# Cross-attention followed by layers of windowed self-attention and gated feed-forward

A Trainium2 kernel in raw Bass, and a series of changes to it. Each change is traced through the code, then its result is given.

The kernel adds a cross-attention result to `x_sb`, then runs `DEPTH` layers of windowed attention and gated feed-forward on the tokens, in tiles of 128. Cross-attention runs as `UNITS` units of `NG` groups, in which the tensor engine turns and weighs score groups while the scalar and vector engines move them; the last unit also starts tiles 0 and 1 of the first layer. The main loop then steps through `N_UNITS` tiles, with the q, k and v projections, the transposes around them and the feed-forward sums sharing two PSUM "front" banks through `enter_front`. Each engine has its own instruction stream, and counted semaphores order them: a producer raises a count with `then_inc`, and a consumer waits with `wait_ge`. Weights arrive on the sync queue, partly behind waits such as `pads_set`, which guards the padded last block of `w2_sb`.

## The inputs

The reference program's inputs, by name, type and shape:

~~~text
x: float32 [1, 1024, 128]
ctx_1024: float32 [1, 6404, 128]
L0_xattn_Wk: float32 [128, 128]
L0_xattn_Wv: float32 [128, 128]
L0_xattn_bv: float32 [128]
L0_xattn_Wq: float32 [128, 128]
L0_xattn_bq: float32 [128]
L0_xattn_Wo: float32 [128, 128]
L0_xattn_bo: float32 [128]
L0_ffn_wqkv: float32 [2, 128, 1536]
L0_ffn_q_scale: float32 [2, 64]
L0_ffn_k_scale: float32 [2, 64]
L0_ffn_wo: float32 [2, 512, 128]
L0_ffn_ln_g: float32 [2, 128]
L0_ffn_ln_b: float32 [2, 128]
L0_ffn_w1: float32 [2, 128, 682]
L0_ffn_b1: float32 [2, 682]
L0_ffn_w2: float32 [2, 341, 128]
L0_ffn_b2: float32 [2, 128]
~~~

## The kernel

This version passes the check below. Parts that the changes do not touch are left out, as marked.

~~~python
from contextlib import ExitStack
import numpy as np
import concourse.bass as bass
from concourse import mybir
ALU = mybir.AluOpType
ACT = mybir.ActivationFunctionType
AX_X = mybir.AxisListType.X
F32 = mybir.dt.float32
F32R = mybir.dt.float32r
P = 128
MASKED = -1e30
class Shapes:
    def __init__(self, x, ctx, w1):
        _, self.n, self.d = x.shape
        _, self.keys, _ = ctx.shape
        self.tiles = self.n // P
        self.ktiles = self.keys // P
        self.tail = self.keys - self.ktiles * P
        self.hid = w1.shape[2] // 2
def shape_constants(n, heads_dim, window):
    half = np.arange(0, heads_dim, 2, dtype=np.float32)
    inv_freq = (1.0 / 10000.0 ** (half / np.float32(heads_dim))).astype(np.float32)
# ... lines 23 to 45 left out
def xattn_ffn_kernel(nc, x, ctx_1024, Wk, Wv, bv, Wq, bq, Wo, bo,
# ... lines 47 to 49 left out
    D = sh.d
    NT, KT, TAIL, NKEYS = sh.tiles, sh.ktiles, sh.tail, sh.keys
    DEPTH = wqkv.shape[0]
    INNER = wqkv.shape[2] // 3
    HD = q_scale.shape[1]
    H = INNER // HD
    HID = sh.hid
    WIN = HD
    SCALE = float(1.0 / np.sqrt(np.float32(D)))
    QK_SCALE = 8.0
    EPS = 1e-5
    PAIRS = NT // 2
    HALVES = 2
    UNITS = PAIRS * HALVES
    HK = KT // HALVES
    half0 = [h * HK * P for h in range(HALVES)]
    hkeys = [HK * P, HK * P + TAIL]
    CH = 4
    CB = HK * P // (2 * CH)
    chunks = [[(c * 2 * CB, CB, CB + (TAIL if h == HALVES - 1 and c == CH - 1 else 0)) for c in range(CH)]
              for h in range(HALVES)]
    G = 2
    NG = (HK + G) // G
    SC_STEP = {g: g for g in range(2 * CH)}
# ... lines 74 to 84 left out
    at = {e: i for i, e in enumerate(ring)}
    def merges_at(u):
        if u == UNITS - 1:
            return PAIRS - 1
        return u // HALVES - 1 if u and u % HALVES == 0 else None
    T_CT = 4
    N_CT = (KT + T_CT) // T_CT
    FIRST_CT = -(-hkeys[0] // (T_CT * P))
# ... lines 93 to 102 left out
    RING = 4
    N_UNITS = DEPTH * NT
    GT = 4
    NG_F = NT // GT
    NBLK = (HID + P - 1) // P
    VS = 4
    blk = [(b * P, min(P, HID - b * P)) for b in range(NBLK)]
    HID_PAD = blk[-1][1] // 32 * 32
    B2_ROW = -(-blk[-1][1] // 32) * 32
    assert B2_ROW < P
    with ExitStack() as ctx:
        def sem(name):
            return ctx.enter_context(nc.semaphore(name))
        def sb(name, shape, dt=F32, stack=ctx):
            return stack.enter_context(nc.sbuf_tensor(name, shape, dt))
        psum = ctx.enter_context(nc.psum_tensor("psum", [P, 8, 512], F32))
        x_sb = sb("x_sb", [P, NT, D])
        y_sb = [sb(f"y{l}", [P, NT, D]) for l in range(DEPTH)]
        mat = sb("mat", [P, 3, P])
        ident, down, edge = mat[:, 0, :], mat[:, 1, :], mat[:, 2, :]
        stats = sb("stats", [P, NT, 6])
        mv = sb("mv", [P, NT, 2])
        rstd = sb("rstd", [P, NT, 1])
        minus_half = sb("minus_half", [P, 2 * H])
        warm = sb("warm", [1, 1])
        first = ExitStack()
        with first:
            a = lambda name, shape, dt=F32: sb(name, shape, dt, first)
            keyT = a("keyT", [P, 2, NKEYS], F32R)
            qh = a("qh", [P, 2, NT * P], F32R)
            qT = a("qT", [P, NT * P])
            w4 = a("w4", [P, 4, D])
            S0 = a("S0", [P, 2, hkeys[-1]])
            EARLY = 4 * (2 * NKEYS + 3 * NT * P + 4 * D + 2 * hkeys[-1])
# ... lines 137 to 139 left out
            LATE = EARLY + 4 * (2 * (KT + 1) * D + 2 * hkeys[-1] + RING * G * 4 * P)
# ... lines 141 to 163 left out
        def f(name, shape, dt=F32):
            taken_bytes[0] += 4 * int(np.prod(shape[1:]))
            return sb(name, shape, dt, second)
# ... lines 167 to 215 left out
        LOADS = 5
# ... lines 217 to 257 left out
        FFN_LOADS = 2 + DEPTH * (3 * NBLK + 2)
        G_LOADS = 3 * DEPTH
        @block.sync
        def _(sp):
            sp.dma_start(x_sb[:, :, :], x_tok).then_inc(ld_x, 16)
            sp.dma_start(ident, mats[:, 0, :]).then_inc(ld_m, 16)
            def load_context(i):
                sp.dma_start(raw[:, i * piece:(i + 1) * piece, :],
                             ctx_whole[:, i * piece:(i + 1) * piece, :]).then_inc(ld_c[i], 16)
            def load_weight(i, w):
                sp.dma_start(w4[:, i, :], w).then_inc(ld_w, 16)
            load_context(0)
            load_weight(3, Wo)
            load_weight(0, Wq)
            load_weight(1, Wk)
            sp.dma_start(bqc[:, :], bq.rearrange("(p a) -> p a", a=1)).then_inc(ld_bq, 16)
            load_weight(2, Wv)
            load_context(1)
            sp.dma_start(bvc[:, :], bv.rearrange("(p a) -> p a", a=1)).then_inc(ld_b, 16)
            sp.dma_start(bob[:, :], bo.rearrange("(a d) -> a d", a=1).broadcast_to([P, D])).then_inc(ld_b, 16)
            for i in range(2, LOADS):
                load_context(i)
            sp.dma_start(rawt[0:TAIL, :], ctx_1024[0, KT * P:NKEYS, :]).then_inc(ld_t, 16)
            sp.dma_start(mat[:, 1:3, :], mats[:, 1:3, :]).then_inc(ld_s, 16)
            sp.wait_ge(scores_ready, UNITS * 2 * CH)
            sp.dma_start(wqkv_sb[:, :, :], wqkv.rearrange("l p n -> p l n")).then_inc(ld_qkv, 16)
            for l in range(DEPTH):
                sp.dma_start(rotl[:, l, :, :, :, :],
                             rot_tab.rearrange("p t (c k d) -> p t c k d", c=2, k=2)).then_inc(ld_g, 16)
                for i, s in enumerate((q_scale, k_scale)):
                    sp.dma_start(sc_b[:, i, l, :], s[l:l + 1, :].broadcast_to([P, HD])).then_inc(ld_g, 16)
            sp.dma_start(mask[:, :, :], mask_tab).then_inc(ld_k, 16)
            sp.wait_ge(pv_done, UNITS * NG)
            sp.dma_start(wo_sb[:, :, :, :], wo.rearrange("l (c p) n -> p l c n", p=P)).then_inc(ld_wo, 16)
            sp.dma_start(wbsb[:, :, :], w1.rearrange("l p n -> p l n")).then_inc(ld_f, 16)
            for l in range(DEPTH):
                for b, (c0, w) in enumerate(blk):
                    if b == NBLK - 1:
                        sp.wait_ge(pads_set, 1)
                    sp.dma_start(w2_sb[0:w, l, b, :], w2[l, c0:c0 + w, :]).then_inc(ld_f, 16)
                    for k in range(2):
                        sp.dma_start(b1c[0:w, l, k, b:b + 1],
                                     b1[l, k * HID + c0:k * HID + c0 + w].rearrange("(p a) -> p a", a=1)).then_inc(ld_f, 16)
                sp.dma_start(lnc[:, 0, l:l + 1], ln_g[l, :].rearrange("(p a) -> p a", a=1)).then_inc(ld_f, 16)
                sp.dma_start(lnc[:, 1, l:l + 1], ln_b[l, :].rearrange("(p a) -> p a", a=1)).then_inc(ld_f, 16)
            sp.dma_start(w2_sb[B2_ROW:B2_ROW + 1, :, NBLK - 1, :], b2.rearrange("(a l) d -> a l d", a=1)).then_inc(ld_f, 16)
            for n in range(N_UNITS):
                sp.wait_ge(f_v_moved, n + 1)
                if n >= VS:
                    sp.wait_ge(a_o, 2 * (n - VS + 2))
                sp.dma_start(v_prev[:, n % VS, :], v_sb[WIN:2 * WIN, n % VS, :]).then_inc(f_vp[n % VS], 16)
            for g in range(NT // GT):
                sp.wait_ge(x_out, g + 1)
                sp.dma_start(out_tok[:, g * GT:(g + 1) * GT, :], x_sb[:, g * GT:(g + 1) * GT, :]).then_inc(stored, 16)
            sp.wait_ge(stored, 16 * (NT // GT))
        def three(pe, o, lh, ll, rh, rl):
            pe.matmul(o, lh, rh, start=True, stop=False)
            pe.matmul(o, lh, rl, start=False, stop=False)
            return pe.matmul(o, ll, rh, start=False, stop=True)
        def cross_tensor(pe):
# ... lines 318 to 334 left out
            def query(b):
                pe.wait_ge(x_moved, b + 1)
                pe.wait_ge(pre_act, 2)
                pe.matmul(psum[:, b, :], wqk, qT[:, b * 512:(b + 1) * 512], start=True, stop=True).then_inc(q_made, 1)
            pe.wait_ge(ld_m, 16)
            turn_context(0)
# ... lines 341 to 343 left out
            pe.matmul(psum[:, 0, D:2 * D], w4[:, 0, :], w4[:, 1, :], start=True, stop=True)
            pe.matmul(psum[:, 0, 2 * D:2 * D + 1], w4[:, 1, :], bqc[:, :], start=True, stop=True).then_inc(pre_pe, 1)
            turn_x(0)
            pe.wait_ge(pre_act, 1)
            pe.wait_ge(bvr_ready, 1)
            pe.matmul(psum[:, 1, 0:D], w4[:, 2, :], woT, start=True, stop=True)
            pe.matmul(psum[:, 1, D:2 * D], bvr[:, :], woT, start=True, stop=True).then_inc(pre_pe, 1)
            turn_context(1)
            query(0)
# ... lines 353 to 387 left out
            def weigh(u, g):
                h = u % HALVES
                if g == 0 and u:
                    pe.wait_ge(acc_read, u)
                i = at["T", u, g]
                pe.wait_ge(ring_done, i + 1)
                slot = (u * NG + g) % RING
                for s, (c0, rows, t) in enumerate(group(h, g)):
                    if u < HALVES:
                        pe.wait_ge(vl_ready, t // piece + 1)
                    start, stop = g == 0 and s == 0, g == NG - 1 and s == len(group(h, g)) - 1
                    pe.matmul(psum[:, 6, :], vals[0:rows, 0, t, :],
                              turned[0:rows, slot, s, :, :].rearrange("p a b -> p (a b)"), start=start, stop=stop)
                    m = pe.matmul(psum[:, 7, 0:256], vals[0:rows, 1, t, :], turned[0:rows, slot, s, 0, :],
                                  start=start, stop=stop)
                m.then_inc(pv_done, 1)
# ... lines 404 to 415 left out
            pe.wait_ge(ct_low, N_CT)
            for u in range(UNITS):
                for g in range(NG):
                    turn(u, g)
                    if u and g == 3:
                        output(u - 1)
                    if g in SC_STEP and u + 1 < UNITS:
                        scores(u + 1, *divmod(SC_STEP[g], CH))
                    if u == UNITS - 1:
                        if g == 2:
                            pe.wait_ge(scores_moved, UNITS * 2 * CH)
                            turn_y(pe, 0)
                        if g == 4:
                            project(pe, 0)
                        if g == 5:
                            turn_y(pe, 1)
                        if g == 9:
                            project(pe, 1)
                    if g >= 2:
                        weigh(u, g - 2)
                weigh(u, NG - 2)
                if u == UNITS - 1:
                    turn_qk(pe, 0)
                weigh(u, NG - 1)
        def last_output(pe):
            pe.wait_ge(acc_read, UNITS)
            for j in range(2):
                m = pe.matmul(psum[:, 6, j * P:(j + 1) * P], uT[:, j * P:(j + 1) * P], wvo[:, :], start=True, stop=True)
            m.then_inc(last_made, 1)
        def place(n):
            return divmod(n, NT)
        def is_unit(n):
            return 0 <= n < N_UNITS
        def group_from(n, lag):
            m = n - lag
            return m // GT - 1 if m > 0 and m % GT == 0 and m // GT - 1 < DEPTH * NG_F else None
        LAST_STEP = N_UNITS + 3
# ... lines 453 to 472 left out
        def front_bank(kind, n):
            return fat[kind, n] % 2
        def enter_front(pe, kind, n):
            i = fat[kind, n]
            if i >= 2:
                before, m = front[i - 2]
                pe.wait_ge(taken[before], m + 1)
            return psum[:, i % 2, :]
        def turn_y(pe, n):
            l, t = place(n)
            if l == 0:
                pe.wait_ge(y0_ready, t // 2 + 1)
            else:
                pe.wait_ge(m_y, (l - 1) * NG_F + t // GT + 1)
            b = enter_front(pe, "yT", n)
            pe.transpose(b[:, 0:P], y_sb[l][:, t, :], ident).then_inc(f_yT, 1)
        def project(pe, n):
            l, t = place(n)
            if n == 0:
                pe.wait_ge(ld_qkv, 16)
            pe.wait_ge(f_hT, n + 1)
            h = hT[l][:, WIN + t * P:WIN + (t + 1) * P]
            for i, (kind, made) in enumerate((("q", f_q), ("k", f_k), ("v", f_v))):
                b = enter_front(pe, kind, n)
                pe.matmul(b[:, 0:INNER], h, wqkv_sb[:, l, i * INNER:(i + 1) * INNER], start=True, stop=True)\
                  .then_inc(made, 1)
        def turn_qk(pe, n):
            pe.wait_ge(f_rsum, n + 1)
            b = enter_front(pe, "qT", n)
            for a_ in range(H // 2):
                m = pe.transpose(b[:, a_ * P:(a_ + 1) * P],
                                 ra[:, n % 2, 0, 2 * a_:2 * a_ + 2, :].rearrange("p h d -> p (h d)"), ident)
            m.then_inc(f_qT, 1)
            pe.wait_ge(f_kn, n + 1)
            b = enter_front(pe, "kT", n)
            for a_ in range(H // 2):
                m = pe.transpose(b[:, a_ * P:(a_ + 1) * P],
                                 kn[:, 2 * a_:2 * a_ + 2, :].rearrange("p h d -> p (h d)"), ident)
            m.then_inc(f_kT, 1)
        def moved_b(i):
            return sum(k // 2 % NT > 0 for k in range(i + 1))
        def att_scores(pe, n, hg):
            l, t = place(n)
            pe.wait_ge(f_qT_moved, n + 1)
            pe.wait_ge(f_kT_moved, n + 1)
            if n == 0 and hg == 0:
                pe.wait_ge(const_ready, 2)
                pe.wait_ge(ends_set, 1)
            if n:
                pe.wait_ge(a_tA, 2 * (n - 1) + hg + 1)
                if moved_b(2 * (n - 1) + hg):
                    pe.wait_ge(a_tB, moved_b(2 * (n - 1) + hg))
            for b in range(2):
                pe.matmul(psum[:, 2 + 2 * hg + b, 0:2 * (WIN + P)].rearrange("p (h k) -> p h k", h=2), ident_r[:, :],
                          mask_r[:, min(t, 1), :].unsqueeze(1).broadcast_to([P, 2, WIN + P]), start=True, stop=False)
            for e in range(2):
                pr = 2 * hg + e
                for b in range(2):
                    rows = slice(b * HD, (b + 1) * HD)
                    m = pe.matmul(psum[:, 2 + 2 * hg + b, e * (WIN + P):(e + 1) * (WIN + P)], qTh[rows, n % 2, pr, :],
                                  kTh[rows, pr, t * P:t * P + WIN + P], start=False, stop=(e == 1))
            m.then_inc(a_s, 1)
        def att_turn(pe, n, hg):
            l, t = place(n)
            pe.wait_ge(a_p, 2 * n + hg + 1)
            for e in range(H // 2):
                m = pe.transpose(psum[:, 2 + 2 * hg, e * P:(e + 1) * P], prob[:, hg, e, WIN:WIN + P], ident)
            m.then_inc(a_t, 1)
            if t:
                for e in range(H // 2):
                    m = pe.transpose(psum[0:WIN, 3 + 2 * hg, e * WIN:(e + 1) * WIN], prob[0:WIN, hg, e, 0:WIN],
                                     ident[0:WIN, 0:WIN])
                m.then_inc(a_tb, 1)
        def att_weigh(pe, n, hg):
# ... lines 547 to 555 left out
            elif hg == 0:
                pe.wait_ge(accb_ready, UNITS)
            for e in range(H // 2):
                hd = hg * (H // 2) + e
# ... lines 560 to 606 left out
        def hidden(pe, k):
# ... lines 608 to 611 left out
            pe.wait_ge(a_y1, min(done, (k + 1) * GT + 1))
            for i, (kind, b) in enumerate(wborder):
                if i >= 2:
                    pe.wait_ge(m_gelu if kind else m_mid, k * NBLK + b)
                c0, w = blk[b]
                pe.matmul(psum[0:w, 6 + i % 2, :], wbsb[:, l, kind * HID + c0:kind * HID + c0 + w],
                          h2T[:, :], start=True, stop=True).then_inc(m_w1, 1)
        def feed_out(pe, k):
            l = k // NG_F
            bank = enter_front(pe, "w2", k)
            pe.wait_ge(m_mid, (k + 1) * NBLK)
            for s in range(GT):
                for b, (c0, w) in enumerate(blk):
                    rows = w if b < NBLK - 1 else B2_ROW + 1
                    m = pe.matmul(bank[:, s * D:(s + 1) * D], mid[0:rows, b, s * P:(s + 1) * P], w2_sb[0:rows, l, b, :],
                                  start=(b == 0), stop=(b == NBLK - 1), skip_group_check=True)
            m.then_inc(m_w2, 1)
        @block.tensor
        def _(pe):
            cross_tensor(pe)
            for n in range(0, LAST_STEP):
                feed = group_from(n, 2) is not None
                if is_unit(n):
                    att_scores(pe, n, 0)
                if is_unit(n + 2) and not feed:
                    turn_y(pe, n + 2)
                if is_unit(n):
                    att_scores(pe, n, 1)
                if feed:
                    hidden(pe, group_from(n, 2))
                    feed_out(pe, group_from(n, 2))
                if n == 0:
                    last_output(pe)
                if is_unit(n - 1):
                    turn_o(pe, n - 1)
                if is_unit(n + 2) and not feed:
                    project(pe, n + 2)
                if is_unit(n):
                    att_turn(pe, n, 0)
                if is_unit(n + 2) and feed:
                    turn_y(pe, n + 2)
                if is_unit(n + 1):
                    turn_qk(pe, n + 1)
                if is_unit(n):
                    att_turn(pe, n, 1)
                if is_unit(n + 2) and feed:
                    project(pe, n + 2)
                if group_from(n, 1) is not None:
                    turn_hn(pe, group_from(n, 1))
                if is_unit(n - 1):
                    out_proj(pe, n - 1)
                if is_unit(n):
                    att_weigh(pe, n, 0)
                    att_weigh(pe, n, 1)
                if group_from(n, 0) is not None:
                    shift(pe, group_from(n, 0))
        @block.scalar
        def _(act):
            def context_high(i):
                c0, w = 512 * i, min(512, NKEYS - 512 * i)
                act.wait_ge(ct_ready, i + 1)
                act.copy(keyT[:, 0, c0:c0 + w], psum[:, 4 + i % 4, 0:w]).then_inc(ct_high, 1)
            def move_x(b):
                act.wait_ge(x_turned, b + 1)
# ... lines 676 to 735 left out
            def alphas(p):
                act.wait_ge(alpha_in, p + 1)
                act.activation(al[:, :, :], al[:, :, :], ACT.Exp).then_inc(alpha_ready, 1)
            def key_move(n):
                act.wait_ge(f_k, n + 1)
                if n:
                    act.wait_ge(f_rab, n)
                act.copy(qk[:, 1, :, :], psum[:, front_bank("k", n), :].rearrange("p (h d) -> p h d", h=H))\
                   .then_inc(f_k_moved, 1)
            def squares(n):
                act.wait_ge(f_q_moved, n + 1)
                act.wait_ge(f_k_moved, n + 1)
                if n:
                    act.wait_ge(f_ss, n)
                act.activation(sq[:, :, :], qk[:, :, :, :].rearrange("p k h d -> p (k h) d"), ACT.Square).then_inc(f_sq, 1)
            def qk_turned(n):
                l, t = place(n)
                act.wait_ge(f_qT, n + 1)
                if n >= 2:
                    act.wait_ge(a_s, 2 * (n - 1))
                act.copy(qTh[:, n % 2, :, :], psum[:, front_bank("qT", n), :].rearrange("p (a t) -> p a t", t=P))\
                   .then_inc(f_qT_moved, 1)
                act.wait_ge(f_kT, n + 1)
                if n >= NT:
                    act.wait_ge(a_s, 2 * min(n - NT + 2, NT))
                c = WIN + t * P
                act.copy(kTh[:, :, c:c + P], psum[:, front_bank("kT", n), :].rearrange("p (a t) -> p a t", t=P))\
                   .then_inc(f_kT_moved, 1)
# ... lines 764 to 790 left out
            def shifted(k):
                act.wait_ge(m_sh, k + 1)
                if k:
                    act.wait_ge(m_hn, k)
                act.copy(h2[:, :, HD:D], psum[:, front_bank("shift", k), 0:GT * HD].rearrange("p (s d) -> p s d", d=HD))\
                   .then_inc(m_h2, 1)
            def hn_turned(k):
                l = k // NG_F
                act.wait_ge(m_hT, k + 1)
                if k:
                    act.wait_ge(m_w1, 2 * NBLK * k)
                act.activation(h2T[:, :], psum[:, front_bank("hn", k), :], ACT.Identity, bias=lnc[:, 1, l:l + 1],
                               scale=lnc[:, 0, l:l + 1]).then_inc(m_h2T, 1)
            def gates(k):
                l = k // NG_F
                act.activation(warm[:, :], minus_half[0:1, 0:1], ACT.Gelu)
                if k:
                    act.wait_ge(m_mid, k * NBLK)
                for b, (c0, w) in enumerate(blk):
                    act.wait_ge(m_w1, 2 * NBLK * k + 2 * b + 1)
                    act.activation(gl[0:w, b, :], psum[0:w, 6, :], ACT.Gelu,
                                   bias=b1c[0:w, l, 1, b:b + 1]).then_inc(m_gelu, 1)
            for j, c in exp_steps.values():
                expo(0, j, c)
            for u in range(UNITS):
                for g in range(NG):
                    high(u, g)
                    if g in exp_late:
                        expo(u, *exp_late[g])
                    if g in exp_steps and u + 1 < UNITS:
                        expo(u + 1, *exp_steps[g])
                    if g == 4 and merges_at(u) is not None:
                        alphas(merges_at(u))
                    if u == UNITS - 1:
                        if g == 4:
                            key_move(0)
                        if g == 5:
                            squares(0)
                        if g == 9:
                            key_move(1)
                        if g == 10:
                            squares(1)
                        if g == 12:
                            qk_turned(0)
                acc_b(u)
            for n in range(0, LAST_STEP):
                feed = group_from(n, 2) is not None
                if feed:
                    gates(group_from(n, 2))
                if is_unit(n):
                    probs(n, 0)
# ... lines 842 to 861 left out
        def _(pool):
            pool.memset(minus_half[:, :], -0.5).then_inc(half_set, 1)
            pool.wait_ge(half_set, 1)
            def powers(i, tiles):
                pool.wait_ge(var_ready, i + 1)
                pool.tensor_tensor(rstd[:, tiles, 0], rstd[:, tiles, 0], minus_half[:, tiles], ALU.pow).then_inc(rstd_ready, 1)
            powers(0, norm_parts[0])
            powers(1, norm_parts[1])
# ... lines 870 to 879 left out
            pool.tensor_copy(mask_r[:, :, :], mask[:, :, :]).then_inc(const_ready, 1)
            pool.tensor_copy(ident_r[:, :], ident).then_inc(const_ready, 1)
            pool.wait_ge(ld_g, 16 * G_LOADS)
            hh = HD // 2
            for l in range(DEPTH):
# ... lines 885 to 891 left out
                m.then_inc(rot_ready, 1)
            def rotate(n):
                pool.wait_ge(f_rab, n + 1)
                pool.tensor_tensor(ra[:, n % 2, :, :, :], ra[:, n % 2, :, :, :], rb[:, :, :, :], ALU.add).then_inc(f_rsum, 1)
                pool.wait_ge(f_ss, n + 1)
                if n >= 2:
                    pool.wait_ge(f_kn, n - 1)
                pool.tensor_tensor(rinv[:, n % 2, :], ss[:, :], minus_half[:, :], ALU.pow).then_inc(f_rinv, 1)
            def left_half(k):
                l, g = divmod(k, NG_F)
                pool.wait_ge(a_y1, (k + 1) * GT)
                if k:
                    pool.wait_ge(m_hn, k)
                pool.tensor_copy(h2[:, :, 0:HD], y1[l][:, g * GT:(g + 1) * GT, 0:HD]).then_inc(m_left, 1)
                pool.wait_ge(m_var, k + 1)
                pool.tensor_tensor(frs[:, :], fve[:, :], minus_half[:, 0:GT], ALU.pow).then_inc(m_rs, 1)
            for n in range(-2, LAST_STEP):
                if is_unit(n + 2):
                    rotate(n + 2)
                if n == 1:
                    powers(3, norm_parts[3])
                if group_from(n, 0) is not None:
                    left_half(group_from(n, 0))
        @block.vector
        def _(dve):
            links = [0]
            def link(ins):
                links[0] += 1
                ins.then_inc(dve_link, 1)
                dve.wait_ge(dve_link, links[0])
            def channel_sums(ts):
                for t in ts:
                    m = dve.bn_stats(stats[:, t, :], x_sb[:, t, :])
                return m
            def norm_stats(i, sums=True):
                ts = range(NT)[norm_parts[i]]
                if sums:
                    link(channel_sums(ts))
                for t in ts:
                    m = dve.bn_aggr(mv[:, t, :], stats[:, t, :])
                link(m)
                dve.tensor_scalar(rstd[:, norm_parts[i], :], mv[:, norm_parts[i], 1:2], EPS, None, ALU.add)\
                   .then_inc(var_ready, 1)
            def normalise(i, ts=None):
                dve.wait_ge(rstd_ready, i + 1)
                for t in range(NT)[norm_parts[i]] if ts is None else ts:
                    m = dve.tensor_scalar(y_sb[0][:, t, :], x_sb[:, t, :], mv[:, t, 0:1], rstd[:, t, 0:1],
                                          ALU.subtract, ALU.mult)
                return m
# ... lines 941 to 954 left out
            dve.tensor_copy(bvr[:, :], bvc[:, 0:1].broadcast_to([P, P])).then_inc(bvr_ready, 1)
            normalise(0).then_inc(xn_ready, 1)
            context_low(0)
            normalise(1).then_inc(xn_ready, 1)
            dve.wait_ge(pre_act, 2)
            dve.tensor_tensor(bob[:, :], psum[:, 1, D:2 * D], bob[:, :], ALU.add).then_inc(bias_made, 1)
# ... lines 961 to 967 left out
            def move_scores(u, j, c):
# ... lines 969 to 971 left out
                S = Sh[h]
# ... lines 973 to 1007 left out
            def acc_a(u):
                dve.wait_ge(accb_ready, u + 1)
                if u:
                    dve.wait_ge(ring_ready, at["O", u - 1, 0] + 1)
                link(dve.tensor_tensor(uT[:, :], psum[:, 6, 0:256], accb[:, :], ALU.add))
                dve.tensor_tensor(uT[:, :], psum[:, 6, 256:512], uT[:, :], ALU.add).then_inc(acc_read, 1)
            def move_output(u):
                if u < UNITS - 1:
                    dve.wait_ge(ring_ready, at["O", u, 0] + 1)
                    bank, moved = 4 + at["O", u, 0] % 2, ring_done
                else:
                    dve.wait_ge(last_made, 1)
                    bank, moved = 6, last_read
                dve.tensor_copy(oh[:, u % HALVES, :, :],
                                psum[:, bank, 0:256].rearrange("p (j d) -> p j d", d=D)).then_inc(moved, 1)
                dve.wait_ge(moved, at["O", u, 0] + 1 if u < UNITS - 1 else 1)
            def merge_in(p):
                u0, u1 = HALVES * p, HALVES * p + 1
                if p:
                    dve.wait_ge(alpha_ready, p)
                link(dve.tensor_tensor(mmin[:, :], nmax[:, u0, :], nmax[:, u1, :], ALU.min))
                for h, u in ((0, u0), (1, u1)):
                    m = dve.tensor_tensor(al[:, h, :], mmin[:, :], nmax[:, u, :], ALU.subtract)
                m.then_inc(alpha_in, 1)
            def merge_weights(p):
                u0, u1 = HALVES * p, HALVES * p + 1
                dve.wait_ge(alpha_ready, p + 1)
                for h, u in ((0, u0), (1, u1)):
                    dve.wait_ge(prob_ready, exp_at[u, 1, CH - 1] + 1)
                    m = dve.tensor_reduce(zs[:, h, :], zpart[:, u, :, :], AX_X, ALU.add)
                link(m)
                link(dve.tensor_tensor(zs[:, :, :], zs[:, :, :], al[:, :, :], ALU.mult))
                link(dve.tensor_tensor(zt[:, :], zs[:, 0, :], zs[:, 1, :], ALU.add))
                link(dve.reciprocal(zt[:, :], zt[:, :]))
                for j in range(2):
                    m = dve.tensor_scalar(al[:, :, j], al[:, :, j], zt[:, j:j + 1], None, ALU.mult)
                link(m)
            def merge(p, h):
                for j in range(2):
                    m = dve.scalar_tensor_tensor(x_sb[:, 2 * p + j, :], oh[:, h, j, :], al[:, h, j:j + 1],
                                                 x_sb[:, 2 * p + j, :], ALU.mult, ALU.add)
                link(m)
            hh = HD // 2
            def h_turn(n):
                l, t = place(n)
                dve.wait_ge(f_yT, n + 1)
                c = WIN + t * P
                dve.tensor_copy(hT[l][0:HD, c:c + P], psum[0:HD, front_bank("yT", n), 0:P])
                dve.tensor_copy(hT[l][HD:D, c + 1:c + 1 + P], psum[HD:D, front_bank("yT", n), 0:P]).then_inc(f_hT, 1)
            def query_move(n):
                dve.wait_ge(f_q, n + 1)
                if n:
                    dve.wait_ge(f_sq, n)
                    dve.wait_ge(f_rab, n)
                dve.tensor_copy(qk[:, 0, :, :], psum[:, front_bank("q", n), :].rearrange("p (h d) -> p h d", h=H))\
                   .then_inc(f_q_moved, 1)
            def value_move(n):
                dve.wait_ge(f_v, n + 1)
                if n >= VS:
                    dve.wait_ge(a_o, 2 * (n - VS + 1))
                    dve.wait_ge(f_vp[n % VS], 16 * (n // VS))
                dve.tensor_copy(v_sb[:, n % VS, :], psum[:, front_bank("v", n), :]).then_inc(f_v_moved, 1)
            def rotate(n, k):
                l, t = place(n)
                if t == 0:
                    dve.wait_ge(rot_ready, l + 1)
                dve.wait_ge(f_q_moved, n + 1)
                dve.wait_ge(f_k_moved, n + 1)
                if n:
                    dve.wait_ge(f_rsum, n)
                if n >= 2:
                    dve.wait_ge(f_qT, n - 1)
                dve.tensor_tensor(ra[:, n % 2, k, :, :], qk[:, k, :, :],
                                  rotl[:, l, t, 0, k, :].unsqueeze(1).broadcast_to([P, H, HD]), ALU.mult)
                for e in range(2):
                    m = dve.tensor_tensor(rb[:, k, :, e * hh:(e + 1) * hh], qk[:, k, :, (1 - e) * hh:(2 - e) * hh],
                                          rotl[:, l, t, 1, k, e * hh:(e + 1) * hh].unsqueeze(1).broadcast_to([P, H, hh]),
                                          ALU.mult)
                if k == 1:
                    m.then_inc(f_rab, 1)
            def square_sums(n):
                dve.wait_ge(f_sq, n + 1)
                if n:
                    dve.wait_ge(f_rinv, n)
                link(dve.tensor_reduce(ss[:, :], sq[:, :, :], AX_X, ALU.add))
                dve.tensor_scalar(ss[:, :], ss[:, :], 1e-24, None, ALU.max).then_inc(f_ss, 1)
            def query_factor(n):
                dve.wait_ge(f_rinv, n + 1)
                if n >= 3:
                    dve.wait_ge(a_p, 2 * (n - 2))
                dve.tensor_scalar(r8[:, n % 3, :], rinv[:, n % 2, 0:H], QK_SCALE, None, ALU.mult).then_inc(f_r8, 1)
            def key_norm(n):
                dve.wait_ge(f_rinv, n + 1)
                dve.wait_ge(f_rsum, n + 1)
                if n:
                    dve.wait_ge(f_kT, n)
                dve.tensor_tensor(kn[:, :, :], ra[:, n % 2, 1, :, :],
                                  rinv[:, n % 2, H:2 * H].unsqueeze(2).broadcast_to([P, H, HD]), ALU.mult).then_inc(f_kn, 1)
            def maxima(n, hg):
                i = 2 * n + hg
# ... lines 1108 to 1126 left out
            def o_norm(n):
# ... lines 1128 to 1132 left out
                dve.tensor_tensor(o_sb[:, :, :], psum[:, 7, :].rearrange("p (h d) -> p h d", h=H),
                                  rz[:, :].unsqueeze(2).broadcast_to([P, H, HD]), ALU.mult).then_inc(a_on, 1)
                dve.wait_ge(a_on, n + 1)
            def add_att(n):
                l, t = place(n)
                dve.wait_ge(a_wo, n + 1)
                dve.tensor_tensor(y1[l][:, t, :], psum[:, 6, 0:D], y_sb[l][:, t, :], ALU.add).then_inc(a_y1, 1)
            def group_stats(k):
                dve.wait_ge(m_h2, k + 1)
                dve.wait_ge(m_left, k + 1)
                if k:
                    dve.wait_ge(m_rs, k)
                for s in range(GT):
                    m = dve.bn_stats(fstats[:, s, :], h2[:, s, :])
                link(m)
                for s in range(GT):
                    m = dve.bn_aggr(fmv[:, s, :], fstats[:, s, :])
                link(m)
                dve.tensor_scalar(fve[:, :], fmv[:, :, 1], EPS, None, ALU.add).then_inc(m_var, 1)
# ... lines 1152 to 1160 left out
            def gated(k):
# ... lines 1162 to 1164 left out
                for b, (c0, w) in enumerate(blk):
                    dve.wait_ge(m_gelu, k * NBLK + b + 1)
                    dve.wait_ge(m_w1, 2 * NBLK * k + 2 * b + 2)
                    dve.scalar_tensor_tensor(mid[0:w, b, :], psum[0:w, 7, :],
                                             b1c[0:w, l, 0, b:b + 1], gl[0:w, b, :], ALU.add, ALU.mult).then_inc(m_mid, 1)
            def add_feed(k):
                l, g = divmod(k, NG_F)
# ... lines 1172 to 1185 left out
            for u in range(UNITS):
                for g in range(NG):
                    low(u, g)
                    if u == 0 and g == 9:
                        link(dve.tensor_tensor(x_sb[:, :, :], x_sb[:, :, :],
                                               bob[:, :].unsqueeze(1).broadcast_to([P, NT, D]), ALU.add))
                    if u and g == 3:
                        move_output(u - 1)
                        if merges_at(u) is not None:
                            merge_in(merges_at(u))
                    if merges_at(u) is not None and u < UNITS - 1:
                        if g == 8:
                            merge_weights(merges_at(u))
                        if g in (9, 10):
                            merge(merges_at(u), g - 9)
                    if g in SC_STEP and u + 1 < UNITS:
                        move_scores(u + 1, *divmod(SC_STEP[g], CH))
                    if u == UNITS - 2:
                        if g == 8:
                            link(channel_sums(range(0, 4)))
                        if g == 11:
                            link(channel_sums(range(4, NT - 2)))
                            norm_stats(2, sums=False)
                    if u == UNITS - 1:
                        if g == 0:
                            link(dve.memset(hT[0][:, 0:WIN + 1], 0.0))
                        if g == 1:
                            dve.memset(kTh[:, :, 0:WIN], 0.0).then_inc(ends_set, 1)
                        if g < PAIRS - 1:
                            normalise(2, (2 * g, 2 * g + 1)).then_inc(y0_ready, 1)
                        if g == 2:
                            h_turn(0)
                        if g == 4:
                            query_move(0)
                            value_move(0)
                        if g == 5:
                            h_turn(1)
                        if g == 6:
                            rotate(0, 0)
                        if g == 7:
                            rotate(0, 1)
                        if g == 8:
                            square_sums(0)
                        if g == 9:
                            query_move(1)
                        if g == 10:
                            value_move(1)
                            merge_weights(PAIRS - 1)
                        if g == 11:
                            rotate(1, 0)
                        if g == 12:
                            query_factor(0)
                            key_norm(0)
                            rotate(1, 1)
                            square_sums(1)
                acc_a(u)
            link(dve.memset(hT[1][:, 0:WIN + 1], 0.0))
            dve.memset(w2_sb[HID_PAD:P, :, NBLK - 1, :], 0.0).then_inc(pads_set, 1)
            link(dve.memset(mid[HID_PAD:P, NBLK - 1, :], 0.0))
            link(dve.memset(mid[B2_ROW:B2_ROW + 1, NBLK - 1, :], 1.0))
            for n in range(0, LAST_STEP):
                feed = group_from(n, 2) is not None
                if is_unit(n):
                    maxima(n, 0)
                if is_unit(n + 2) and not feed:
                    h_turn(n + 2)
                if is_unit(n):
                    maxima(n, 1)
                if feed:
                    gated(group_from(n, 2))
                    add_feed(group_from(n, 2))
                if is_unit(n + 2) and not feed:
                    query_move(n + 2)
                if group_from(n, 1) is not None:
                    group_stats(group_from(n, 1))
                if is_unit(n + 1):
                    query_factor(n + 1)
                    key_norm(n + 1)
                if is_unit(n + 2) and not feed:
                    value_move(n + 2)
                if is_unit(n + 2) and feed:
                    h_turn(n + 2)
                if is_unit(n):
                    turned_b(n, 0)
                if group_from(n, 1) is not None:
                    group_norm(group_from(n, 1))
                if is_unit(n + 2) and feed:
                    query_move(n + 2)
# ... lines 1274 to 1276 left out
                if is_unit(n + 2):
                    rotate(n + 2, 0)
                    rotate(n + 2, 1)
                if is_unit(n) and not feed:
                    turned_b(n, 1)
                if is_unit(n - 1):
                    add_att(n - 1)
                if is_unit(n + 2):
                    square_sums(n + 2)
                if is_unit(n):
                    o_norm(n)
                if n == 0:
                    move_output(UNITS - 1)
                    merge(PAIRS - 1, 0)
                if n == 1:
                    merge(PAIRS - 1, 1)
                    norm_stats(3)
                if n == 2:
                    normalise(3).then_inc(y0_ready, 1)
_INS = ['x', 'ctx_1024', 'L0_xattn_Wk', 'L0_xattn_Wv', 'L0_xattn_bv', 'L0_xattn_Wq', 'L0_xattn_bq', 'L0_xattn_Wo',
        'L0_xattn_bo', 'L0_ffn_wqkv', 'L0_ffn_q_scale', 'L0_ffn_k_scale', 'L0_ffn_wo', 'L0_ffn_ln_g', 'L0_ffn_ln_b',
        'L0_ffn_w1', 'L0_ffn_b1', 'L0_ffn_w2', 'L0_ffn_b2']
_OUTS = [((1, 1024, 128), 'float32')]
def kernel(**inputs):
    import numpy as _np
    import concourse.bacc as _bacc
    from concourse import mybir as _mybir
    from concourse.bass_utils import run_bass_kernel_spmd as _run
    nc = _bacc.Bacc("TRN2", target_bir_lowering=False, num_devices=1)
# ... lines 1306 to 1309 left out
    for name, a in given.items():
        arrays[f"in_{name}_dram"] = a
        args.append(nc.dram_tensor(f"in_{name}_dram", a.shape, _mybir.dt.from_np(a.dtype), kind="ExternalInput").ap())
    for i, (shape, dtype) in enumerate(_OUTS):
        dt = _mybir.dt.from_np(_np.dtype(dtype))
        args.append(nc.dram_tensor(f"out_{i}_dram", shape, dt, kind="ExternalOutput").ap())
# ... lines 1316 to 1320 left out
~~~

## The check

Each version is built for the chip and then run in the instruction-level simulator with its race detector on. The run must end, and the outputs must be finite and agree with the reference within bounds. A version can fail by a data race (a PSUM bank conflict among them), a semaphore race, a deadlock, NaN or inf, wrong values, a read of memory that it has not written, or a refusal by the build. The simulator fills memory that was never written with NaN and refuses most reads of bytes that still belong to an earlier tile.

## Change 1, to the kernel above

~~~diff
--- before.py
+++ after.py
@@ -619,10 +619,10 @@
         def feed_out(pe, k):
             l = k // NG_F
             bank = enter_front(pe, "w2", k)
-            pe.wait_ge(m_mid, (k + 1) * NBLK)
-            for s in range(GT):
-                for b, (c0, w) in enumerate(blk):
-                    rows = w if b < NBLK - 1 else B2_ROW + 1
+            for b, (c0, w) in enumerate(blk):
+                pe.wait_ge(m_mid, k * NBLK + b + 1)
+                rows = w if b < NBLK - 1 else B2_ROW + 1
+                for s in range(GT):
                     m = pe.matmul(bank[:, s * D:(s + 1) * D], mid[0:rows, b, s * P:(s + 1) * P], w2_sb[0:rows, l, b, :],
                                   start=(b == 0), stop=(b == NBLK - 1), skip_group_check=True)
             m.then_inc(m_w2, 1)
~~~

The change makes `feed_out` loop over hidden blocks outside and token tiles inside, waiting on `m_mid` block by block instead of once for all blocks. Two things are to be checked: whether each tile's partial sum in `bank` keeps accumulating across the `start=True` matmuls of the other tiles, and whether `m_mid` at `k * NBLK + b + 1` guarantees that block `b` of `mid` is complete.

`bank` is `psum[:, i % 2, :]`, one bank of 512 fp32 columns, which the four tiles (`GT = 4`, `D` = 128) fill in slices of 128 columns on all partitions. `start=(b == 0)` now holds for four matmuls in a row, one per tile. The Trainium skill's page "PSUM — Partial Sum Buffer" states that such a matmul clears the written bits of the whole 2 KiB bank in the quadrants it writes. After `s == 3` only tile 3's bits are set; tiles 0, 1 and 2 keep their block-0 data with the bits clear. At `b == 1` tile 3 adds, but tiles 0 to 2 overwrite and lose block 0.

`gated` issues one `scalar_tensor_tensor` per block in ascending `b`, each with `.then_inc(m_mid, 1)`, and group `k` starts from `k * NBLK`. A count of `k * NBLK + b + 1` includes block `b`'s own completed write, so the finer wait holds. Three of every four token tiles miss their first hidden block's share.

Verdict: it gives wrong values.

Result: the version gave wrong values.

~~~text
output 0 (1, 1024, 128): relative error 5.997e-01 (under 2e-2 is asked for); farthest at (0, 761, 91): -0.30036336183547974 for 67.68473815917969
~~~

## Change 2, to the kernel above

~~~diff
--- before.py
+++ after.py
@@ -124,7 +124,6 @@
         mv = sb("mv", [P, NT, 2])
         rstd = sb("rstd", [P, NT, 1])
         minus_half = sb("minus_half", [P, 2 * H])
-        warm = sb("warm", [1, 1])
         first = ExitStack()
         with first:
             a = lambda name, shape, dt=F32: sb(name, shape, dt, first)
@@ -429,13 +428,13 @@
                             project(pe, 0)
                         if g == 5:
                             turn_y(pe, 1)
-                        if g == 9:
+                        if g == 8:
                             project(pe, 1)
+                        if g == 12:
+                            turn_qk(pe, 0)
                     if g >= 2:
                         weigh(u, g - 2)
                 weigh(u, NG - 2)
-                if u == UNITS - 1:
-                    turn_qk(pe, 0)
                 weigh(u, NG - 1)
         def last_output(pe):
             pe.wait_ge(acc_read, UNITS)
@@ -523,13 +522,13 @@
                 if moved_b(2 * (n - 1) + hg):
                     pe.wait_ge(a_tB, moved_b(2 * (n - 1) + hg))
             for b in range(2):
-                pe.matmul(psum[:, 2 + 2 * hg + b, 0:2 * (WIN + P)].rearrange("p (h k) -> p h k", h=2), ident_r[:, :],
+                rows = slice(b * HD, (b + 1) * HD)
+                sc = psum[:, 2 + 2 * hg + b, :]
+                pe.matmul(sc[:, 0:2 * (WIN + P)].rearrange("p (h k) -> p h k", h=2), ident_r[:, :],
                           mask_r[:, min(t, 1), :].unsqueeze(1).broadcast_to([P, 2, WIN + P]), start=True, stop=False)
-            for e in range(2):
-                pr = 2 * hg + e
-                for b in range(2):
-                    rows = slice(b * HD, (b + 1) * HD)
-                    m = pe.matmul(psum[:, 2 + 2 * hg + b, e * (WIN + P):(e + 1) * (WIN + P)], qTh[rows, n % 2, pr, :],
+                for e in range(2):
+                    pr = 2 * hg + e
+                    m = pe.matmul(sc[:, e * (WIN + P):(e + 1) * (WIN + P)], qTh[rows, n % 2, pr, :],
                                   kTh[rows, pr, t * P:t * P + WIN + P], start=False, stop=(e == 1))
             m.then_inc(a_s, 1)
         def att_turn(pe, n, hg):
@@ -618,13 +617,14 @@
                           h2T[:, :], start=True, stop=True).then_inc(m_w1, 1)
         def feed_out(pe, k):
             l = k // NG_F
+            pe.wait_ge(m_mid, (k + 1) * NBLK)
             bank = enter_front(pe, "w2", k)
-            pe.wait_ge(m_mid, (k + 1) * NBLK)
             for s in range(GT):
+                o = bank[:, s * D:(s + 1) * D]
                 for b, (c0, w) in enumerate(blk):
                     rows = w if b < NBLK - 1 else B2_ROW + 1
-                    m = pe.matmul(bank[:, s * D:(s + 1) * D], mid[0:rows, b, s * P:(s + 1) * P], w2_sb[0:rows, l, b, :],
-                                  start=(b == 0), stop=(b == NBLK - 1), skip_group_check=True)
+                    m = pe.matmul(o, mid[0:rows, b, s * P:(s + 1) * P], w2_sb[0:rows, l, b, :], start=(b == 0),
+                                  stop=(b == NBLK - 1), skip_group_check=True)
             m.then_inc(m_w2, 1)
         @block.tensor
         def _(pe):
@@ -803,7 +803,6 @@
                                scale=lnc[:, 0, l:l + 1]).then_inc(m_h2T, 1)
             def gates(k):
                 l = k // NG_F
-                act.activation(warm[:, :], minus_half[0:1, 0:1], ACT.Gelu)
                 if k:
                     act.wait_ge(m_mid, k * NBLK)
                 for b, (c0, w) in enumerate(blk):
@@ -1225,9 +1224,9 @@
                         if g == 7:
                             rotate(0, 1)
                         if g == 8:
+                            query_move(1)
+                        if g == 9:
                             square_sums(0)
-                        if g == 9:
-                            query_move(1)
                         if g == 10:
                             value_move(1)
                             merge_weights(PAIRS - 1)
~~~

The change removes `warm`, moves `project(pe, 1)`, `turn_qk(pe, 0)`, `query_move(1)` and `square_sums(0)` within the last unit, and reorders `att_scores` by bank. Two things are to be checked: whether `turn_qk(pe, 0)` at `g == 12` waits only on increments reachable without later tensor-engine work, and whether `squares(0)` and `rotate(0, 0)` have read `qk[:, 0]` before `query_move(1)` overwrites it.

`turn_qk(pe, 0)` waits for `f_rsum` and `f_kn` at 1. Pool raises `f_rsum` after `rotate(0, 1)` at vector `g == 7`. `key_norm(0)` raises `f_kn` at vector `g == 12`; its `f_rinv` follows `square_sums(0)` at `g == 9`. Ahead of it, `query_move(1)` and `value_move(1)` need `project(pe, 1)` from tensor `g == 8`, and `rotate(1, 0)` needs `key_move(1)` from scalar `g == 9`. The readers of the `yT`, `q`, `k` and `v` front entries of units 0 and 1 all stand at `g <= 10`. For group 12 the tensor engine has already issued `turn(u, 12)`, and `weigh(u, 8)`, last user of that `turned` slot (`RING = 4`), at `g == 10`. Nothing behind `turn_qk` on its own queue is needed.

`squares(0)` raises `f_sq` on completion. The last op of `rotate(0, 1)` raises `f_rab`, behind `rotate(0, 0)` in the same in-order queue. `query_move(1)` waits for both at 1, so both reads of `qk[:, 0]` precede its write. `square_sums(0)`, now later, reads `sq`, which `squares(1)` rewrites only after `f_ss` is 1.

Verdict: it passes the check.

Result: the version passed the check.

## Change 3, on top of change 2

~~~diff
--- before.py
+++ after.py
@@ -825,9 +825,9 @@
                             key_move(0)
                         if g == 5:
                             squares(0)
+                        if g == 8:
+                            key_move(1)
                         if g == 9:
-                            key_move(1)
-                        if g == 10:
                             squares(1)
                         if g == 12:
                             qk_turned(0)
@@ -1057,7 +1057,6 @@
                 dve.wait_ge(f_q, n + 1)
                 if n:
                     dve.wait_ge(f_sq, n)
-                    dve.wait_ge(f_rab, n)
                 dve.tensor_copy(qk[:, 0, :, :], psum[:, front_bank("q", n), :].rearrange("p (h d) -> p h d", h=H))\
                    .then_inc(f_q_moved, 1)
             def value_move(n):
~~~

The change moves `key_move(1)` and `squares(1)` one group earlier on the scalar engine and drops the `f_rab` wait from `query_move`. Two things are to be checked: whether the reads of `qk[:, 0]` by `rotate(n - 1, 0)` are ordered before `query_move(n)` overwrites it, and whether `squares(1)` at `g == 9` waits only on increments the vector engine can reach.

On the vector queue `rotate(0, 0)` reads `qk[:, 0]` at `g == 6`, `rotate(0, 1)` follows at `g == 7`, and `query_move(1)` rewrites `qk[:, 0]` at `g == 8`. The waits that `query_move(1)` itself keeps are `f_q` at 2 and `f_sq` at 1. `f_q` comes from `project(pe, 1)`. `f_sq` comes from `squares(0)`, which itself waits only for `f_q_moved` and `f_k_moved` at 1, both raised before `rotate(0, 0)`. The dropped `f_rab` carried the completion of `rotate(0, 1)`, and with it `rotate(0, 0)`. The `link` inside `square_sums(0)` would carry it too, but stands at `g == 9`, after the write. The write to `qk` is thus unsynchronized with the rotation's read.

`squares(1)` at scalar `g == 9` needs `f_q_moved` at 2 from vector `g == 8`, `f_k_moved` at 2 from its own queue, and `f_ss` at 1 from `square_sums(0)` at vector `g == 9`, whose `f_sq` dates from scalar `g == 5`; no circle closes.

The vector queue is strict FIFO and three `rotate(0, 1)` ops intervene, but queue order alone is not a wait, and the detector asks for one.

Verdict: it fails with a data race.

Result: the version failed with a data race.

~~~text
RaceCondition: Single-core race (core 0)
WRITE(qk) without proper synchronization with prior op READ(qk) which is DVE instruction #343, but this WRITE is only synchronized with DVE instructions through #342.
Prior Instruction I-5661 : DVE TensorTensor wait:S[f_k_moved]>=1 out=[dt.float32@ra_set:[[2048, 128], [1, 512]]] in=[dt.float32@qk_set:[[1024, 128], [1, 512]], dt.float32@rotl_set:[[4096, 128], [0, 8], [1, 64]]] op=AluOpType.mult 
Current Instruction I-5676 : DVE TensorCopy wait:S[f_sq]>=1 out=[dt.float32@qk_set:[[1024, 128], [1, 512]]] in=[dt.float32@psum_set+512:[[4096, 128], [1, 512]]]  update:S[f_q_moved]++1
~~~

## Change 4, on top of change 2

This one passes the check and is taken as given; later changes start from it.

~~~diff
--- before.py
+++ after.py
@@ -421,16 +421,16 @@
                     if g in SC_STEP and u + 1 < UNITS:
                         scores(u + 1, *divmod(SC_STEP[g], CH))
                     if u == UNITS - 1:
-                        if g == 2:
+                        if g == 1:
                             pe.wait_ge(scores_moved, UNITS * 2 * CH)
                             turn_y(pe, 0)
-                        if g == 4:
+                        if g == 3:
                             project(pe, 0)
-                        if g == 5:
+                        if g == 6:
                             turn_y(pe, 1)
                         if g == 8:
                             project(pe, 1)
-                        if g == 12:
+                        if g == 11:
                             turn_qk(pe, 0)
                     if g >= 2:
                         weigh(u, g - 2)
@@ -821,13 +821,13 @@
                     if g == 4 and merges_at(u) is not None:
                         alphas(merges_at(u))
                     if u == UNITS - 1:
+                        if g == 3:
+                            key_move(0)
                         if g == 4:
-                            key_move(0)
-                        if g == 5:
                             squares(0)
+                        if g == 8:
+                            key_move(1)
                         if g == 9:
-                            key_move(1)
-                        if g == 10:
                             squares(1)
                         if g == 12:
                             qk_turned(0)
@@ -1057,7 +1057,6 @@
                 dve.wait_ge(f_q, n + 1)
                 if n:
                     dve.wait_ge(f_sq, n)
-                    dve.wait_ge(f_rab, n)
                 dve.tensor_copy(qk[:, 0, :, :], psum[:, front_bank("q", n), :].rearrange("p (h d) -> p h d", h=H))\
                    .then_inc(f_q_moved, 1)
             def value_move(n):
@@ -1193,55 +1192,51 @@
                         if merges_at(u) is not None:
                             merge_in(merges_at(u))
                     if merges_at(u) is not None and u < UNITS - 1:
-                        if g == 8:
+                        if g == 5:
                             merge_weights(merges_at(u))
-                        if g in (9, 10):
-                            merge(merges_at(u), g - 9)
+                        if g in (6, 7):
+                            merge(merges_at(u), g - 6)
                     if g in SC_STEP and u + 1 < UNITS:
                         move_scores(u + 1, *divmod(SC_STEP[g], CH))
                     if u == UNITS - 2:
-                        if g == 8:
-                            link(channel_sums(range(0, 4)))
-                        if g == 11:
-                            link(channel_sums(range(4, NT - 2)))
+                        if 8 <= g < 8 + PAIRS - 1:
+                            link(channel_sums((2 * (g - 8), 2 * (g - 8) + 1)))
+                        if g == 8 + PAIRS - 1:
                             norm_stats(2, sums=False)
                     if u == UNITS - 1:
+                        if g < PAIRS - 1:
+                            normalise(2, (2 * g, 2 * g + 1)).then_inc(y0_ready, 1)
                         if g == 0:
                             link(dve.memset(hT[0][:, 0:WIN + 1], 0.0))
                         if g == 1:
                             dve.memset(kTh[:, :, 0:WIN], 0.0).then_inc(ends_set, 1)
-                        if g < PAIRS - 1:
-                            normalise(2, (2 * g, 2 * g + 1)).then_inc(y0_ready, 1)
                         if g == 2:
                             h_turn(0)
+                        if g == 3:
+                            query_move(0)
                         if g == 4:
-                            query_move(0)
                             value_move(0)
                         if g == 5:
+                            rotate(0, 0)
+                        if g == 6:
+                            rotate(0, 1)
+                        if g == 7:
                             h_turn(1)
-                        if g == 6:
-                            rotate(0, 0)
-                        if g == 7:
-                            rotate(0, 1)
+                            square_sums(0)
                         if g == 8:
                             query_move(1)
+                            merge_weights(PAIRS - 1)
                         if g == 9:
-                            square_sums(0)
+                            value_move(1)
                         if g == 10:
-                            value_move(1)
-                            merge_weights(PAIRS - 1)
+                            query_factor(0)
+                            key_norm(0)
                         if g == 11:
                             rotate(1, 0)
                         if g == 12:
-                            query_factor(0)
-                            key_norm(0)
                             rotate(1, 1)
                             square_sums(1)
                 acc_a(u)
-            link(dve.memset(hT[1][:, 0:WIN + 1], 0.0))
-            dve.memset(w2_sb[HID_PAD:P, :, NBLK - 1, :], 0.0).then_inc(pads_set, 1)
-            link(dve.memset(mid[HID_PAD:P, NBLK - 1, :], 0.0))
-            link(dve.memset(mid[B2_ROW:B2_ROW + 1, NBLK - 1, :], 1.0))
             for n in range(0, LAST_STEP):
                 feed = group_from(n, 2) is not None
                 if is_unit(n):
@@ -1255,8 +1250,6 @@
                     add_feed(group_from(n, 2))
                 if is_unit(n + 2) and not feed:
                     query_move(n + 2)
-                if group_from(n, 1) is not None:
-                    group_stats(group_from(n, 1))
                 if is_unit(n + 1):
                     query_factor(n + 1)
                     key_norm(n + 1)
@@ -1287,11 +1280,16 @@
                 if n == 0:
                     move_output(UNITS - 1)
                     merge(PAIRS - 1, 0)
-                if n == 1:
                     merge(PAIRS - 1, 1)
                     norm_stats(3)
-                if n == 2:
+                    link(dve.memset(hT[1][:, 0:WIN + 1], 0.0))
+                    dve.memset(w2_sb[HID_PAD:P, :, NBLK - 1, :], 0.0).then_inc(pads_set, 1)
+                    link(dve.memset(mid[HID_PAD:P, NBLK - 1, :], 0.0))
+                    link(dve.memset(mid[B2_ROW:B2_ROW + 1, NBLK - 1, :], 1.0))
+                if n == 1:
                     normalise(3).then_inc(y0_ready, 1)
+                if group_from(n, 0) is not None:
+                    group_stats(group_from(n, 0))
 _INS = ['x', 'ctx_1024', 'L0_xattn_Wk', 'L0_xattn_Wv', 'L0_xattn_bv', 'L0_xattn_Wq', 'L0_xattn_bq', 'L0_xattn_Wo',
         'L0_xattn_bo', 'L0_ffn_wqkv', 'L0_ffn_q_scale', 'L0_ffn_k_scale', 'L0_ffn_wo', 'L0_ffn_ln_g', 'L0_ffn_ln_b',
         'L0_ffn_w1', 'L0_ffn_b1', 'L0_ffn_w2', 'L0_ffn_b2']
~~~

## Change 5, on top of change 4

~~~diff
--- before.py
+++ after.py
@@ -907,7 +907,7 @@
             for n in range(-2, LAST_STEP):
                 if is_unit(n + 2):
                     rotate(n + 2)
-                if n == 1:
+                if n == 0:
                     powers(3, norm_parts[3])
                 if group_from(n, 0) is not None:
                     left_half(group_from(n, 0))
@@ -1234,9 +1234,15 @@
                         if g == 11:
                             rotate(1, 0)
                         if g == 12:
+                            query_factor(0)
+                            key_norm(0)
                             rotate(1, 1)
                             square_sums(1)
                 acc_a(u)
+            link(dve.memset(hT[1][:, 0:WIN + 1], 0.0))
+            dve.memset(w2_sb[HID_PAD:P, :, NBLK - 1, :], 0.0).then_inc(pads_set, 1)
+            link(dve.memset(mid[HID_PAD:P, NBLK - 1, :], 0.0))
+            link(dve.memset(mid[B2_ROW:B2_ROW + 1, NBLK - 1, :], 1.0))
             for n in range(0, LAST_STEP):
                 feed = group_from(n, 2) is not None
                 if is_unit(n):
~~~

The change moves `powers(3, ...)` one step earlier and adds `query_factor(0)`, `key_norm(0)` and the four padding memsets at points before the main loop, keeping the existing calls. Two things are to be checked: whether every memset of `w2_sb` is ordered before the loads that `pads_set` releases, and whether `kn` and the `f_kn` count stay right for `turn_qk`.

`dve.memset(w2_sb[HID_PAD:P, :, NBLK - 1, :], 0.0).then_inc(pads_set, 1)` now stands twice: once after the unit loop and once at the end of step `n == 0`, where the version it starts from already has it. Of `pads_set` the sync queue asks only `sp.wait_ge(pads_set, 1)`, so the first memset releases the loads of block `NBLK - 1` and of the `b2` row. The second memset covers the same block from partition `HID_PAD` up, which takes in the load's rows from `HID_PAD` to `w - 1` and row `B2_ROW`. It waits for no `ld_f` count, so it races the load and can put zeros over delivered weights.

`key_norm(0)` runs at `g == 10` and again at `g == 12`, so `f_kn` is 2 before the loop and `turn_qk(pe, 1)`'s wait no longer proves `key_norm(1)`. That is a second fault. At step 0 it stays covered: two entries before `kT` of unit 1 in issue order is `v` of unit 2, whose reader `value_move(2)` follows `key_norm(1)` on the vector queue. The write to `w2_sb` is met first.

Verdict: it fails with a data race.

Result: the version failed with a data race.

~~~text
RaceCondition: Single-core race (core 0)
WRITE(w2_sb) without proper synchronization with prior op WRITE(w2_sb) that updates ld_f to 128, but this WRITE only waited on ld_f >= 0. The prior op is SDMA packets on HWDGE queue of SP (qSPDynamicHW) engines 0,1,2,3,4 (#32 on engine 0).
Prior Instruction I-87 :  SP DMACopy wait:S[pads_set]>=1 out=[dt.float32@w2_sb_set+256:[[768, 85], [1, 128]]] in=[dt.float32@in_L0_ffn_w2_dram_set+32768:[[128, 85], [1, 128]]] queue=qSPDynamicHW mode=Copy oob_is_err=True cce_op=AluOpType.bypass single_packet=False ant_dge_precooked=True  update:S[ld_f]+=16
Current Instruction I-5816 : DVE Memset wait:S[dve_link]>=86 out=[dt.float32@w2_sb_set+49408:[[768, 64], [384, 2], [1, 128]]] mode=Const constant=0  update:S[pads_set]++1
~~~
